# A change to a kernel

A Trainium2 kernel in Tile. Each change is traced through the code before it is run; then its result is given, and at the end why.

## The inputs

From the reference program:

~~~python
kernel_name = 'mk_adj_preln_d4_adj_512_17d222'
~~~

The reference program's inputs, by name, type and shape:

~~~text
x: float32 [128, 64, 512]
adj: float32 [128, 64, 64]
nodemask: float32 [128, 64]
L0_gnn_Wqk: float32 [512, 1024]
L0_gnn_Wv: float32 [512, 512]
L1_gnn_Wq_w: float32 [512, 512]
L1_gnn_Wq_b: float32 [512]
L1_gnn_Wk_w: float32 [512, 512]
L1_gnn_Wk_b: float32 [512]
L1_gnn_Wv_w: float32 [512, 512]
L1_gnn_Wv_b: float32 [512]
L2_gnn_Wq: float32 [512, 512]
L2_gnn_bq: float32 [512]
L2_gnn_Wk: float32 [512, 512]
L2_gnn_bk: float32 [512]
L2_gnn_Wv: float32 [512, 512]
L2_gnn_bv: float32 [512]
L2_gnn_Wo: float32 [512, 512]
L2_gnn_bo: float32 [512]
L3_gnn_Wv: float32 [512, 512]
L3_gnn_bv: float32 [512]
L3_gnn_aw: float32 [1024, 1]
L3_gnn_ab: float32 [1]
L3_gnn_Wk: float32 [3, 512, 512]
L3_gnn_bk: float32 [3, 512]
~~~

## The kernel

This version passes the check below.

~~~python
from contextlib import ExitStack
import concourse.bass as bass
import concourse.tile as tile
from concourse import mybir
from concourse.masks import make_identity
from concourse._compat import with_exitstack
FP = mybir.dt.float32
AF = mybir.ActivationFunctionType
ALU = mybir.AluOpType
AX = mybir.AxisListType
P = 128
N = 64
D = 512
K = D // P
H = 8
TT = 2
T = TT * P
EPS = 1e-5
@with_exitstack
def kernel_body(ctx: ExitStack, tc: tile.TileContext, a: dict, out: bass.AP):
    nc = tc.nc
    x_d, adj_d, adjT_d = a["x"], a["adj"], a["adjT"]
    n_tok = x_d.shape[0]
    n_blk = n_tok // T
    const = ctx.enter_context(tc.tile_pool(name="const", bufs=1))
    wpool = ctx.enter_context(tc.tile_pool(name="weights", bufs=1))
    big = ctx.enter_context(tc.tile_pool(name="big", bufs=2))
    med = ctx.enter_context(tc.tile_pool(name="med", bufs=3))
    small = ctx.enter_context(tc.tile_pool(name="small", bufs=4))
    ps_tr = ctx.enter_context(tc.tile_pool(name="ps_tr", bufs=2, space=bass.MemoryType.PSUM))
    ps_mm = ctx.enter_context(tc.tile_pool(name="ps_mm", bufs=3, space=bass.MemoryType.PSUM))
    ps_sc = ctx.enter_context(tc.tile_pool(name="ps_sc", bufs=2, space=bass.MemoryType.PSUM))
    ps_sm = ctx.enter_context(tc.tile_pool(name="ps_sm", bufs=1, space=bass.MemoryType.PSUM))
    def load(b: int):
        x = big.tile([P, TT, D], FP, tag="x", name=f"x_{b}", bufs=3)
        nc.sync.dma_start(x, x_d[b * T : (b + 1) * T, :].rearrange("(t p) d -> p t d", p=P))
        adj = med.tile([P, TT, N], FP, tag="adj", name=f"adj_{b}")
        nc.sync.dma_start(adj, adj_d[b * T : (b + 1) * T, :].rearrange("(t p) j -> p t j", p=P))
        adjT = med.tile([P, TT, N], FP, tag="adjT", name=f"adjT_{b}")
        nc.sync.dma_start(adjT, adjT_d[b * T : (b + 1) * T, :].rearrange("(t p) j -> p t j", p=P))
        return x, adj, adjT
    first = load(0)
    def weight(name: str, cols: int, engine):
        w = wpool.tile([P, K, cols], FP, tag=name, name=name)
        engine.dma_start(w, a[name].rearrange("(k p) o -> p k o", p=P))
        return w
    def column(name: str):
        c = const.tile([P, K], FP, tag=name, name=name)
        nc.scalar.dma_start(c, a[name])
        return c
    def row(name: str):
        r = const.tile([P, D], FP, tag=name, name=name)
        nc.scalar.dma_start(r, a[name].to_broadcast([P, D]))
        return r
    places = {"q": "L3_Wk2", "k": "L2_Wo", "qT": "L3_Wk0", "kT": "L3_Wk1"}
    def factor(ap, which: str, layer: int):
        w = wpool.tile([P, K, D], FP, tag=places[which], name=f"{which}_{layer}")
        nc.scalar.dma_start(w, ap.rearrange("(k p) o -> p k o", p=P))
        return w
    f0 = [factor(a["L0_Wqk"][:, i * D : (i + 1) * D], c, 0) for i, c in enumerate("qk")]
    w0v = weight("L0_Wv", D, nc.scalar)
    mcol = const.tile([P, n_tok // P], FP, tag="mcol", name="mcol")
    nc.scalar.dma_start(mcol, a["maskcol"])
    b1q, b1k, b1v = column("L1_bq"), column("L1_bk"), row("L1_bv")
    w1v = weight("L1_Wv", D, nc.scalar)
    b2q, b2k, b2v, b2o = column("L2_bq"), column("L2_bk"), row("L2_bv"), row("L2_bo")
    w2q, w2k, w2v = (weight(f"L2_W{c}", D, nc.scalar) for c in "qkv")
    ident = const.tile([P, P], FP, tag="ident", name="ident")
    make_identity(nc, ident)
    ones_bd = const.tile([P, P], FP, tag="ones_bd", name="ones_bd")
    nc.gpsimd.memset(ones_bd, 0.0)
    eye = const.tile([P, N], FP, tag="eye", name="eye")
    for g in range(2):
        h = slice(g * N, (g + 1) * N)
        nc.vector.memset(ones_bd[h, h], 1.0)
        nc.vector.tensor_copy(eye[h, :], ident[h, h])
    neghalf = const.tile([P, TT], FP, tag="neghalf", name="neghalf")
    nc.gpsimd.memset(neghalf, -0.5)
    msc = const.tile([P, n_tok // P], FP, tag="msc", name="msc")
    nc.vector.tensor_scalar(msc, mcol, float(D) ** -0.5, None, ALU.mult)
    n_bd = 4
    bds = []
    for i in range(n_bd):
        e = const.tile([P, TT, P], FP, tag=f"bd{i}", name=f"bd{i}")
        nc.gpsimd.memset(e, 0.0)
        bds.append(e)
    pbds = []
    for i in range(2):
        e = const.tile([P, TT, H // 2, P], FP, tag=f"pbd{i}", name=f"pbd{i}")
        nc.gpsimd.memset(e, 0.0)
        pbds.append(e)
    turn = [0]
    def next_bd():
        turn[0] += 1
        return bds[turn[0] % n_bd]
    def norm_T(x, name: str):
        stats = small.tile([P, TT, 6], FP, tag="stats", name=f"stats_{name}")
        mv = small.tile([P, TT, 2], FP, tag="mv", name=f"mv_{name}")
        for t in range(TT):
            nc.vector.bn_stats(stats[:, t, :], x[:, t, :])
            nc.vector.bn_aggr(mv[:, t, :], stats[:, t, :])
        ve = small.tile([P, TT], FP, tag="ve", name=f"ve_{name}")
        nc.vector.tensor_scalar(ve, mv[:, :, 1], EPS, None, ALU.add)
        rstd = small.tile([P, TT], FP, tag="rstd", name=f"rstd_{name}")
        nc.gpsimd.tensor_tensor(rstd, ve, neghalf, ALU.pow)
        nmr = small.tile([P, TT], FP, tag="nmr", name=f"nmr_{name}")
        nc.vector.scalar_tensor_tensor(nmr, mv[:, :, 0], -1.0, rstd, ALU.mult, ALU.mult)
        hT = big.tile([P, K, T], FP, tag="hT", name=f"hT_{name}")
        hs = []
        for t in range(TT):
            h = med.tile([P, D], FP, tag="h", name=f"h_{name}_{t}", bufs=6)
            hs.append(h)
            nc.scalar.activation(
                h, x[:, t, :], AF.Relu, bias=nmr[:, t : t + 1], scale=rstd[:, t : t + 1]
            )
            pt = ps_tr.tile([P, K, P], FP, tag="tr", name=f"tr_{name}_{t}")
            for k in range(K):
                nc.tensor.transpose(pt[:, k, :], h[:, k * P : (k + 1) * P], ident)
            nc.vector.tensor_copy(hT[:, :, t * P : (t + 1) * P], pt)
        return hs, hT
    def project_T(hT, w, col0: int, bias, tag: str, name: str):
        y = big.tile([P, K, T], FP, tag=tag, name=f"{tag}_{name}")
        per = D // T
        for m0 in range(0, K, per):
            pm = ps_mm.tile([P, per, T], FP, tag="mm", name=f"pm_{tag}_{name}_{m0}")
            for i in range(per):
                c = col0 + (m0 + i) * P
                for k in range(K):
                    nc.tensor.matmul(
                        pm[:, i, :], w[:, k, c : c + P], hT[:, k, :],
                        start=(k == 0), stop=(k == K - 1),
                    )
            ys = y[:, m0 : m0 + per, :]
            if bias is None:
                nc.scalar.copy(ys, pm)
            else:
                for i in range(per):
                    nc.scalar.activation(
                        ys[:, i, :], pm[:, i, :], AF.Identity,
                        bias=bias[:, m0 + i : m0 + i + 1],
                    )
        return y
    def project(hT, w, t: int, name: str, stop: bool = True):
        pm = ps_mm.tile([P, D], FP, tag="mm", name=f"pm_{name}_{t}")
        for k in range(K):
            nc.tensor.matmul(
                pm, hT[:, k, t * P : (t + 1) * P], w[:, k, :],
                start=(k == 0), stop=stop and k == K - 1,
            )
        return pm
    def products(uT, vT, name: str):
        ps = ps_sc.tile([P, TT, N], FP, tag="sc", name=f"sc_{name}")
        for t in range(TT):
            for g in range(2):
                c = slice(t * P + g * N, t * P + (g + 1) * N)
                for k in range(K):
                    nc.tensor.matmul(
                        ps[g * N : (g + 1) * N, t, :], uT[:, k, c], vT[:, k, c],
                        start=(k == 0), stop=(k == K - 1),
                    )
        return ps
    def graph_sums(e, cols: int, name: str):
        ps = ps_sm.tile([P, cols], FP, tag="sm", name=f"sm_{name}")
        nc.tensor.matmul(ps, ones_bd, e, start=True, stop=True)
        return ps
    def normalised_bd(e, eps: float, name: str):
        den = graph_sums(e.rearrange("p t i -> p (t i)"), TT * N, name)
        r = small.tile([P, TT, N], FP, tag="r", name=f"r_{name}", bufs=2)
        rf = r.rearrange("p t i -> p (t i)")
        if eps:
            nc.vector.tensor_scalar(rf, den, eps, None, ALU.add)
            nc.vector.reciprocal(rf, rf)
        else:
            nc.vector.reciprocal(rf, den)
        bd = next_bd()
        for g in range(2):
            h = slice(g * N, (g + 1) * N)
            nc.vector.tensor_tensor(bd[h, :, h], e[h], r[h], ALU.mult)
        return bd
    def transposed(w, which: str, layer: int):
        wT = wpool.tile([P, K, D], FP, tag=places[f"{which}T"], name=f"{which}T_{layer}")
        for m in range(K):
            pt = ps_tr.tile([P, K, P], FP, tag="tr", name=f"tw_{which}{layer}_{m}")
            for k in range(K):
                nc.tensor.transpose(pt[:, k, :], w[:, k, m * P : (m + 1) * P], ident)
            nc.vector.tensor_copy(wT[:, m, :], pt.rearrange("p k i -> p (k i)"))
        return wT
    def folded(aT, bT, layer: int):
        m = wpool.tile([P, K, D], FP, tag=f"fold{layer}", name=f"fold{layer}")
        for i in range(K):
            pm = ps_mm.tile([P, D], FP, tag="mm", name=f"pf_{layer}_{i}")
            for k in range(K):
                nc.tensor.matmul(
                    pm, aT[:, k, i * P : (i + 1) * P], bT[:, k, :],
                    start=(k == 0), stop=(k == K - 1),
                )
            nc.scalar.copy(m[:, i, :], pm)
        return m
    made0, made1 = [], []
    def setup0():
        qT, kT = (transposed(w, c, 0) for w, c in zip(f0, "qk"))
        return (folded(qT, kT, 0),)
    def setup1():
        qT, kT = (transposed(factor(a[f"L1_W{c}"], c, 1), c, 1) for c in "qk")
        m = folded(kT, qT, 1)
        pu = ps_sm.tile([P, K], FP, tag="sm", name="pu1")
        for i in range(K):
            for k in range(K):
                nc.tensor.matmul(
                    pu[:, i : i + 1], qT[:, k, i * P : (i + 1) * P], b1k[:, k : k + 1],
                    start=(k == 0), stop=(k == K - 1),
                )
        u = const.tile([P, K], FP, tag="u1", name="u1")
        nc.vector.tensor_copy(u, pu)
        bqr = med.tile([P, K, P], FP, tag="pT", name="bqr", bufs=2)
        nc.vector.tensor_copy(bqr, b1q.unsqueeze(2).to_broadcast([P, K, P]))
        pc = ps_mm.tile([P, D], FP, tag="mm", name="pc1")
        for k in range(K):
            nc.tensor.matmul(pc, bqr[:, k, :], kT[:, k, :], start=(k == 0), stop=(k == K - 1))
        c = const.tile([P, D], FP, tag="c1", name="c1")
        nc.scalar.copy(c, pc)
        pd = ps_sm.tile([P, 1], FP, tag="sm", name="pd1")
        for k in range(K):
            nc.tensor.matmul(
                pd, bqr[:, k, :], b1k[:, k : k + 1], start=(k == 0), stop=(k == K - 1)
            )
        d = const.tile([P, 1], FP, tag="d1", name="d1")
        nc.vector.tensor_copy(d, pd)
        return m, u, c, d, weight("L2_Wo", D, nc.scalar), [
            weight(f"L3_Wk{i}", D, nc.scalar) for i in range(3)
        ]
    def layer0(b: int, x, adjT):
        hs, hT = norm_T(x, f"0_{b}")
        if not made0:
            made0.extend(setup0())
        (m0,) = made0
        bd = next_bd()
        for g in range(2):
            h = slice(g * N, (g + 1) * N)
            nc.gpsimd.tensor_tensor(
                bd[h, :, h],
                adjT[h],
                mcol[h, b * TT : (b + 1) * TT].unsqueeze(2).to_broadcast([N, TT, N]),
                ALU.mult,
            )
        w = small.tile([P, TT], FP, tag="w", name=f"w_{b}")
        for t in range(TT):
            pa = ps_mm.tile([P, D], FP, tag="mm", name=f"pa_{b}_{t}")
            nc.tensor.matmul(pa, bd[:, t, :], hs[t], start=True, stop=True)
            agg = med.tile([P, D], FP, tag="agg", name=f"agg_{b}_{t}", bufs=2)
            nc.scalar.copy(agg, pa)
            pg = project(hT, m0, t, f"g0_{b}")
            nc.vector.scalar_tensor_tensor(
                agg, pg, msc[:, b * TT + t : b * TT + t + 1], agg, ALU.mult, ALU.mult,
                accum_out=w[:, t : t + 1],
            )
        wd = small.tile([P, TT, N], FP, tag="e", name=f"wd_{b}")
        nc.vector.tensor_tensor(
            wd,
            eye.unsqueeze(1).to_broadcast([P, TT, N]),
            w.unsqueeze(2).to_broadcast([P, TT, N]),
            ALU.mult,
        )
        wrow = graph_sums(wd.rearrange("p t i -> p (t i)"), TT * N, f"w_{b}")
        mx = small.tile([P, TT], FP, tag="mx0", name=f"mx0_{b}")
        nc.vector.tensor_reduce(
            mx, wrow.rearrange("p (t i) -> p t i", t=TT), AX.X, ALU.max
        )
        nc.vector.tensor_tensor(w, w, mx, ALU.subtract)
        ex = small.tile([P, TT], FP, tag="ex", name=f"ex_{b}")
        nc.scalar.activation(ex, w, AF.Exp)
        tot = graph_sums(ex, TT, f"t_{b}")
        att = small.tile([P, TT], FP, tag="att", name=f"att_{b}")
        nc.vector.reciprocal(att, tot)
        nc.vector.tensor_tensor(att, att, ex, ALU.mult)
        for t in range(TT):
            pv = project(hT, w0v, t, f"v0_{b}")
            nc.vector.scalar_tensor_tensor(
                x[:, t, :], pv, att[:, t : t + 1], x[:, t, :], ALU.mult, ALU.add
            )
    def values(hT, w, bias, name: str):
        v = big.tile([P, TT, D], FP, tag="v", name=f"v_{name}")
        for t in range(TT):
            pv = project(hT, w, t, f"v_{name}")
            nc.vector.tensor_tensor(v[:, t, :], pv, bias, ALU.add)
        return v
    def layer1(b: int, x, adjT):
        hs, hT = norm_T(x, f"1_{b}")
        if not made1:
            made1.extend(setup1())
        m1, u1, c1, d1 = made1[:4]
        gT = project_T(hT, m1, 0, u1, "qT", f"1_{b}")
        be = small.tile([P, TT], FP, tag="be", name=f"be_{b}")
        for t in range(TT):
            hc = med.tile([P, D], FP, tag="agg", name=f"hc_{b}_{t}", bufs=2)
            nc.vector.scalar_tensor_tensor(
                hc, hs[t], 1.0, c1, ALU.mult, ALU.mult, accum_out=be[:, t : t + 1]
            )
        nc.vector.tensor_scalar(be, be, d1, None, ALU.add)
        s = products(gT, hT, f"1_{b}")
        v = values(hT, w1v, b1v, f"1_{b}")
        e = small.tile([P, TT, N], FP, tag="e", name=f"e1_{b}")
        for t in range(TT):
            nc.scalar.activation(e[:, t, :], s[:, t, :], AF.Exp, bias=be[:, t : t + 1])
        nc.vector.tensor_tensor(e, e, adjT, ALU.mult)
        bd = normalised_bd(e, 0.0, f"1_{b}")
        for t in range(TT):
            po = ps_mm.tile([P, D], FP, tag="mm", name=f"po1_{b}_{t}")
            nc.tensor.matmul(po, bd[:, t, :], v[:, t, :], start=True, stop=True)
            nc.vector.tensor_tensor(x[:, t, :], po, x[:, t, :], ALU.add)
    def layer2(b: int, x, adj):
        hq = H // 2
        _, hT = norm_T(x, f"2_{b}")
        qT = project_T(hT, w2q, 0, b2q, "qT", f"2_{b}")
        kT = project_T(hT, w2k, 0, b2k, "kT", f"2_{b}")
        ss = [
            ps_sc.tile([P, TT, hq, N], FP, tag="sc", name=f"s2_{b}_{par}") for par in range(2)
        ]
        for t in range(TT):
            for c in range(hq):
                for g in range(2):
                    tok = slice(t * P + g * N, t * P + (g + 1) * N)
                    for par in range(2):
                        f = slice(par * N, (par + 1) * N)
                        nc.tensor.matmul(
                            ss[par][g * N : (g + 1) * N, t, c, :],
                            qT[f, c, tok], kT[f, c, tok],
                            start=True, stop=True,
                        )
        v = values(hT, w2v, b2v, f"2_{b}")
        for t in range(TT):
            nc.gpsimd.tensor_tensor(x[:, t, :], x[:, t, :], b2o, ALU.add)
        for par in range(2):
            e = med.tile([P, TT, hq, N], FP, tag="e2", name=f"e2_{b}_{par}", bufs=2)
            nc.vector.tensor_tensor(
                e, ss[par], adj.unsqueeze(2).to_broadcast([P, TT, hq, N]), ALU.mult
            )
            mx = small.tile([P, TT, hq], FP, tag="mx2", name=f"mx2_{b}_{par}")
            nc.vector.tensor_reduce(mx, e, AX.X, ALU.max)
            nc.vector.tensor_tensor(
                e, e, mx.unsqueeze(3).to_broadcast([P, TT, hq, N]), ALU.subtract
            )
            nc.scalar.activation(e, e, AF.Exp, scale=0.25)
            r = small.tile([P, TT, hq], FP, tag="r2", name=f"r2_{b}_{par}")
            nc.vector.tensor_reduce(r, e, AX.X, ALU.add)
            nc.vector.reciprocal(r, r)
            for g in range(2):
                h = slice(g * N, (g + 1) * N)
                nc.gpsimd.tensor_tensor(
                    pbds[par][h, :, :, h],
                    e[h],
                    r[h].unsqueeze(3).to_broadcast([N, TT, hq, N]),
                    ALU.mult,
                )
        w2o = made1[4]
        cT = big.tile([P, K, T], FP, tag="hT", name=f"cT_{b}")
        for t in range(TT):
            pc = ps_mm.tile([P, hq, P], FP, tag="mm", name=f"pc_{b}_{t}")
            for par in range(2):
                pt = ps_tr.tile([P, hq, P], FP, tag="tr", name=f"tr2_{b}_{t}_{par}")
                for c in range(hq):
                    nc.tensor.transpose(pt[:, c, :], pbds[par][:, t, c, :], ident)
                pT = med.tile([P, hq, P], FP, tag="pT", name=f"pT_{b}_{t}_{par}", bufs=2)
                nc.scalar.copy(pT, pt)
                for c in range(hq):
                    f = (2 * c + par) * N
                    nc.tensor.matmul(
                        pc[par * N : (par + 1) * N, c, :],
                        v[:, t, f : f + N], pT[:, c, :],
                        start=True, stop=True,
                    )
            nc.scalar.copy(cT[:, :, t * P : (t + 1) * P], pc)
        for t in range(TT):
            po = project(cT, w2o, t, f"o2_{b}")
            nc.vector.tensor_tensor(x[:, t, :], po, x[:, t, :], ALU.add)
    def setup3():
        aw = const.tile([P, K, 2], FP, tag="aw", name="aw")
        nc.sync.dma_start(aw, a["L3_aw"])
        bv = const.tile([P, K], FP, tag="bv3", name="bv3")
        nc.sync.dma_start(bv, a["L3_bv"])
        ab = const.tile([P, 1], FP, tag="ab", name="ab")
        nc.sync.dma_start(ab, a["L3_ab"].to_broadcast([P, 1]))
        halves = []
        for i in range(2):
            w = big.tile([P, K // 2, D], FP, tag="v", name=f"w3vT_{i}")
            nc.sync.dma_start(
                w,
                a["L3_WvT"][i * D // 2 : (i + 1) * D // 2, :].rearrange("(k p) o -> p k o", p=P),
            )
            halves.append(w)
        pu = ps_sm.tile([P, K, 2], FP, tag="sm", name="pu")
        for m in range(K):
            for k in range(K):
                nc.tensor.matmul(
                    pu[:, m, :],
                    halves[k // 2][:, k % 2, m * P : (m + 1) * P],
                    aw[:, k, :],
                    start=(k == 0), stop=(k == K - 1),
                )
        u = const.tile([P, K, 2], FP, tag="u", name="u")
        nc.vector.tensor_copy(u, pu)
        ui = const.tile([P, K, P], FP, tag="ui", name="ui")
        nc.vector.tensor_copy(ui, u[:, :, 1:2].to_broadcast([P, K, P]))
        bvr = med.tile([P, K, P], FP, tag="pT", name="bvr", bufs=2)
        nc.vector.tensor_copy(bvr, bv.unsqueeze(2).to_broadcast([P, K, P]))
        pc = ps_sm.tile([P, 2], FP, tag="sm", name="pc3")
        for k in range(K):
            nc.tensor.matmul(pc, bvr[:, k, :], aw[:, k, :], start=(k == 0), stop=(k == K - 1))
        cc = small.tile([P, 2], FP, tag="cc", name="cc", bufs=1)
        nc.vector.tensor_copy(cc, pc)
        c3 = const.tile([P, 1], FP, tag="c3", name="c3")
        nc.vector.tensor_tensor(c3, cc[:, 0:1], cc[:, 1:2], ALU.add)
        nc.vector.tensor_tensor(c3, c3, ab, ALU.add)
        bs = const.tile([P, D], FP, tag="bs", name="bs")
        nc.sync.dma_start(bs, a["L3_bk"][0:1, :].to_broadcast([P, D]))
        for i in range(1, 3):
            bi = med.tile([P, D], FP, tag="agg", name=f"bk{i}", bufs=2)
            nc.sync.dma_start(bi, a["L3_bk"][i : i + 1, :].to_broadcast([P, D]))
            nc.gpsimd.tensor_tensor(bs, bs, bi, ALU.add)
        return u, ui, c3, bs
    made3 = []
    def layer3(b: int, x, adjT):
        _, hT = norm_T(x, f"3_{b}")
        if not made3:
            made3.extend(setup3())
        u, ui, c3, bs = made3
        w3 = made1[5]
        pj = ps_sm.tile([P, TT], FP, tag="sm", name=f"pj_{b}")
        for t in range(TT):
            for k in range(K):
                nc.tensor.matmul(
                    pj[:, t : t + 1], hT[:, k, t * P : (t + 1) * P], u[:, k, 0:1],
                    start=(k == 0), stop=(k == K - 1),
                )
        sj = small.tile([P, TT], FP, tag="sj", name=f"sj_{b}")
        nc.vector.tensor_scalar(sj, pj, c3, None, ALU.add)
        pi = ps_sc.tile([P, TT, P], FP, tag="sc", name=f"pi_{b}")
        for k in range(K):
            nc.tensor.matmul(
                pi.rearrange("p t i -> p (t i)"), ui[:, k, :], hT[:, k, :],
                start=(k == 0), stop=(k == K - 1),
            )
        z = small.tile([P, TT, N], FP, tag="e", name=f"z_{b}")
        for g in range(2):
            h = slice(g * N, (g + 1) * N)
            nc.vector.tensor_tensor(
                z[h], pi[h, :, h], sj[h].unsqueeze(2).to_broadcast([N, TT, N]), ALU.add
            )
        e = small.tile([P, TT, N], FP, tag="e", name=f"e3_{b}")
        nc.vector.scalar_tensor_tensor(e, z, 0.2, z, ALU.mult, ALU.max)
        nc.scalar.activation(e, e, AF.Exp)
        nc.vector.tensor_tensor(e, e, adjT, ALU.mult)
        bd = normalised_bd(e, 1e-12, f"3_{b}")
        y = [None] * TT
        for i in (2, 1, 0):
            for t in range(TT):
                pm = project(hT, w3[i], t, f"y{i}_{b}", stop=(i == 2))
                if i < 2:
                    nc.tensor.matmul(pm, bd[:, t, :], y[t], start=False, stop=True)
                y[t] = med.tile([P, D], FP, tag="y", name=f"y{i}_{b}_{t}", bufs=4)
                if i:
                    nc.scalar.copy(y[t], pm)
                else:
                    nc.vector.tensor_tensor(y[t], pm, bs, ALU.add)
        for t in range(TT):
            nc.vector.scalar_tensor_tensor(
                x[:, t, :], y[t], 0.0, x[:, t, :], ALU.max, ALU.add
            )
        nc.sync.dma_start(out[b * T : (b + 1) * T, :].rearrange("(t p) d -> p t d", p=P), x)
    for b0 in range(0, n_blk, 2):
        pair = [(b, first if b == 0 else load(b)) for b in (b0, b0 + 1)]
        for b, (x, adj, adjT) in pair:
            layer0(b, x, adjT)
        for b, (x, adj, adjT) in pair:
            layer1(b, x, adjT)
        for b, (x, adj, adjT) in pair:
            layer2(b, x, adj)
        for b, (x, adj, adjT) in pair:
            layer3(b, x, adjT)
def _laid_out(i):
    def column(b):
        return b.reshape(K, P).T
    x = i["x"]
    g, n, d = x.shape
    return {
        "x": x.reshape(g * n, d),
        "adj": i["adj"].reshape(g * n, n),
        "adjT": i["adj"].transpose(0, 2, 1).reshape(g * n, n),
        "nodemask": i["nodemask"],
        "maskcol": i["nodemask"].reshape(g * n // P, P).T,
        "L0_Wqk": i["L0_gnn_Wqk"],
        "L0_Wv": i["L0_gnn_Wv"],
        "L1_Wq": i["L1_gnn_Wq_w"].T,
        "L1_Wk": i["L1_gnn_Wk_w"].T,
        "L1_Wv": i["L1_gnn_Wv_w"].T,
        "L1_bq": column(i["L1_gnn_Wq_b"]),
        "L1_bk": column(i["L1_gnn_Wk_b"]),
        "L1_bv": i["L1_gnn_Wv_b"].reshape(1, D),
        "L2_Wq": i["L2_gnn_Wq"].T,
        "L2_Wk": i["L2_gnn_Wk"].T,
        "L2_Wv": i["L2_gnn_Wv"].T,
        "L2_Wo": i["L2_gnn_Wo"].T,
        "L2_bq": column(i["L2_gnn_bq"]),
        "L2_bk": column(i["L2_gnn_bk"]),
        "L2_bv": i["L2_gnn_bv"].reshape(1, D),
        "L2_bo": i["L2_gnn_bo"].reshape(1, D),
        "L3_WvT": i["L3_gnn_Wv"].T,
        "L3_bv": column(i["L3_gnn_bv"]),
        "L3_aw": i["L3_gnn_aw"].reshape(2, K, P).transpose(2, 1, 0),
        "L3_ab": i["L3_gnn_ab"].reshape(1, 1),
        "L3_Wk0": i["L3_gnn_Wk"][0],
        "L3_Wk1": i["L3_gnn_Wk"][1],
        "L3_Wk2": i["L3_gnn_Wk"][2],
        "L3_bk": i["L3_gnn_bk"],
    }
def kernel(**inputs):
    import numpy as _np
    import concourse.bacc as _bacc
    import concourse.tile as _tile
    from concourse import mybir as _mybir
    from concourse.bass_utils import run_bass_kernel_spmd as _run
    nc = _bacc.Bacc("TRN2", target_bir_lowering=False, num_devices=1)
    arrays, args = {}, {}
    for name, v in _laid_out({k: _np.asarray(v) for k, v in inputs.items()}).items():
        v = _np.ascontiguousarray(v)
        arrays[f"in_{name}_dram"] = v
        args[name] = nc.dram_tensor(
            f"in_{name}_dram", v.shape, _mybir.dt.from_np(v.dtype), kind="ExternalInput"
        ).ap()
    shape = inputs["x"].shape
    out = nc.dram_tensor("out_0_dram", (shape[0] * shape[1], shape[2]), FP, kind="ExternalOutput").ap()
    with _tile.TileContext(nc) as tc:
        kernel_body(tc, args, out)
    r = _run(nc, [arrays], core_ids=[0])
    return r.results[0]["out_0_dram"].reshape(shape)
~~~

## The check

Each version is built for the chip and then run in the instruction-level simulator with its race detector on. The run must end, and the outputs must be finite and agree with the reference within bounds. A version can fail by a data race, a semaphore race, a deadlock, NaN or inf, wrong values, a read of memory that it has not written, or a refusal by the build. The simulator fills memory that was never written with NaN and refuses most reads of bytes that still belong to an earlier tile. Tile gives a tile its slot at its first write; tiles of one tag take their slots in the order in which the code first writes them, while other ready work may be reordered; a deadlock over slots is found when the kernel is built.

## Change 1, to the kernel above

~~~diff
--- before.py
+++ after.py
@@ -29,16 +29,18 @@
     small = ctx.enter_context(tc.tile_pool(name="small", bufs=4))
     ps_tr = ctx.enter_context(tc.tile_pool(name="ps_tr", bufs=2, space=bass.MemoryType.PSUM))
     ps_mm = ctx.enter_context(tc.tile_pool(name="ps_mm", bufs=3, space=bass.MemoryType.PSUM))
-    ps_sc = ctx.enter_context(tc.tile_pool(name="ps_sc", bufs=2, space=bass.MemoryType.PSUM))
+    ps_sc = ctx.enter_context(tc.tile_pool(name="ps_sc", bufs=1, space=bass.MemoryType.PSUM))
     ps_sm = ctx.enter_context(tc.tile_pool(name="ps_sm", bufs=1, space=bass.MemoryType.PSUM))
     def load(b: int):
         x = big.tile([P, TT, D], FP, tag="x", name=f"x_{b}", bufs=3)
         nc.sync.dma_start(x, x_d[b * T : (b + 1) * T, :].rearrange("(t p) d -> p t d", p=P))
-        adj = med.tile([P, TT, N], FP, tag="adj", name=f"adj_{b}")
-        nc.sync.dma_start(adj, adj_d[b * T : (b + 1) * T, :].rearrange("(t p) j -> p t j", p=P))
+        adjq = med.tile([P, TT, 2, N], FP, tag="adjq", name=f"adjq_{b}")
+        aq = adj_d[b * T : (b + 1) * T, :].rearrange("(t g q) j -> q t g j", g=2, q=N)
+        for g in range(2):
+            nc.sync.dma_start(adjq[g * N : (g + 1) * N], aq)
         adjT = med.tile([P, TT, N], FP, tag="adjT", name=f"adjT_{b}")
         nc.sync.dma_start(adjT, adjT_d[b * T : (b + 1) * T, :].rearrange("(t p) j -> p t j", p=P))
-        return x, adj, adjT
+        return x, adjq, adjT
     first = load(0)
     def weight(name: str, cols: int, engine):
         w = wpool.tile([P, K, cols], FP, tag=name, name=name)
@@ -84,11 +86,6 @@
         e = const.tile([P, TT, P], FP, tag=f"bd{i}", name=f"bd{i}")
         nc.gpsimd.memset(e, 0.0)
         bds.append(e)
-    pbds = []
-    for i in range(2):
-        e = const.tile([P, TT, H // 2, P], FP, tag=f"pbd{i}", name=f"pbd{i}")
-        nc.gpsimd.memset(e, 0.0)
-        pbds.append(e)
     turn = [0]
     def next_bd():
         turn[0] += 1
@@ -212,7 +209,7 @@
                 )
         u = const.tile([P, K], FP, tag="u1", name="u1")
         nc.vector.tensor_copy(u, pu)
-        bqr = med.tile([P, K, P], FP, tag="pT", name="bqr", bufs=2)
+        bqr = med.tile([P, K, P], FP, tag="pT", name="bqr", bufs=3)
         nc.vector.tensor_copy(bqr, b1q.unsqueeze(2).to_broadcast([P, K, P]))
         pc = ps_mm.tile([P, D], FP, tag="mm", name="pc1")
         for k in range(K):
@@ -308,14 +305,12 @@
             po = ps_mm.tile([P, D], FP, tag="mm", name=f"po1_{b}_{t}")
             nc.tensor.matmul(po, bd[:, t, :], v[:, t, :], start=True, stop=True)
             nc.vector.tensor_tensor(x[:, t, :], po, x[:, t, :], ALU.add)
-    def layer2(b: int, x, adj):
+    def layer2(b: int, x, adjq):
         hq = H // 2
         _, hT = norm_T(x, f"2_{b}")
         qT = project_T(hT, w2q, 0, b2q, "qT", f"2_{b}")
         kT = project_T(hT, w2k, 0, b2k, "kT", f"2_{b}")
-        ss = [
-            ps_sc.tile([P, TT, hq, N], FP, tag="sc", name=f"s2_{b}_{par}") for par in range(2)
-        ]
+        ss = ps_sc.tile([P, TT, hq, 2, N], FP, tag="sc", name=f"s2_{b}")
         for t in range(TT):
             for c in range(hq):
                 for g in range(2):
@@ -323,53 +318,55 @@
                     for par in range(2):
                         f = slice(par * N, (par + 1) * N)
                         nc.tensor.matmul(
-                            ss[par][g * N : (g + 1) * N, t, c, :],
-                            qT[f, c, tok], kT[f, c, tok],
+                            ss[f, t, c, g, :], qT[f, c, tok], kT[f, c, tok],
                             start=True, stop=True,
                         )
         v = values(hT, w2v, b2v, f"2_{b}")
         for t in range(TT):
             nc.gpsimd.tensor_tensor(x[:, t, :], x[:, t, :], b2o, ALU.add)
-        for par in range(2):
-            e = med.tile([P, TT, hq, N], FP, tag="e2", name=f"e2_{b}_{par}", bufs=2)
+        pTs = []
+        for t in range(TT):
+            e = med.tile([P, hq, 2, N], FP, tag="e2", name=f"e2_{b}_{t}", bufs=3)
             nc.vector.tensor_tensor(
-                e, ss[par], adj.unsqueeze(2).to_broadcast([P, TT, hq, N]), ALU.mult
-            )
-            mx = small.tile([P, TT, hq], FP, tag="mx2", name=f"mx2_{b}_{par}")
+                e, ss[:, t], adjq[:, t].unsqueeze(1).to_broadcast([P, hq, 2, N]), ALU.mult
+            )
+            mx = small.tile([P, hq, 2], FP, tag="mx2", name=f"mx2_{b}_{t}")
             nc.vector.tensor_reduce(mx, e, AX.X, ALU.max)
             nc.vector.tensor_tensor(
-                e, e, mx.unsqueeze(3).to_broadcast([P, TT, hq, N]), ALU.subtract
+                e, e, mx.unsqueeze(3).to_broadcast([P, hq, 2, N]), ALU.subtract
             )
             nc.scalar.activation(e, e, AF.Exp, scale=0.25)
-            r = small.tile([P, TT, hq], FP, tag="r2", name=f"r2_{b}_{par}")
+            r = small.tile([P, hq, 2], FP, tag="r2", name=f"r2_{b}_{t}")
             nc.vector.tensor_reduce(r, e, AX.X, ALU.add)
             nc.vector.reciprocal(r, r)
-            for g in range(2):
-                h = slice(g * N, (g + 1) * N)
-                nc.gpsimd.tensor_tensor(
-                    pbds[par][h, :, :, h],
-                    e[h],
-                    r[h].unsqueeze(3).to_broadcast([N, TT, hq, N]),
-                    ALU.mult,
+            nc.gpsimd.tensor_tensor(
+                e, e, r.unsqueeze(3).to_broadcast([P, hq, 2, N]), ALU.mult
+            )
+            pt = ps_tr.tile([P, hq, P], FP, tag="tr", name=f"tr2_{b}_{t}")
+            for c in range(hq):
+                nc.tensor.transpose(
+                    pt[:, c, :], e[:, c].rearrange("p g j -> p (g j)"), ident
                 )
+            pT = med.tile([P, hq, P], FP, tag="pT", name=f"pT_{b}_{t}", bufs=3)
+            nc.scalar.copy(pT, pt)
+            pTs.append(pT)
+        pcs = ps_sc.tile([P, 2, hq, TT, N], FP, tag="sc", name=f"pc_{b}")
+        for t in range(TT):
+            for c in range(hq):
+                for par in range(2):
+                    f = (2 * c + par) * N
+                    for g in range(2):
+                        h = slice(g * N, (g + 1) * N)
+                        nc.tensor.matmul(
+                            pcs[par * N : (par + 1) * N, g, c, t, :],
+                            v[h, t, f : f + N], pTs[t][h, c, par * N : (par + 1) * N],
+                            start=True, stop=True,
+                        )
+        cT = big.tile([P, K, T], FP, tag="hT", name=f"cT_{b}")
+        cg = cT.rearrange("p c (t g q) -> p c t g q", t=TT, g=2)
+        for g in range(2):
+            nc.scalar.copy(cg[:, :, :, g, :], pcs[:, g])
         w2o = made1[4]
-        cT = big.tile([P, K, T], FP, tag="hT", name=f"cT_{b}")
-        for t in range(TT):
-            pc = ps_mm.tile([P, hq, P], FP, tag="mm", name=f"pc_{b}_{t}")
-            for par in range(2):
-                pt = ps_tr.tile([P, hq, P], FP, tag="tr", name=f"tr2_{b}_{t}_{par}")
-                for c in range(hq):
-                    nc.tensor.transpose(pt[:, c, :], pbds[par][:, t, c, :], ident)
-                pT = med.tile([P, hq, P], FP, tag="pT", name=f"pT_{b}_{t}_{par}", bufs=2)
-                nc.scalar.copy(pT, pt)
-                for c in range(hq):
-                    f = (2 * c + par) * N
-                    nc.tensor.matmul(
-                        pc[par * N : (par + 1) * N, c, :],
-                        v[:, t, f : f + N], pT[:, c, :],
-                        start=True, stop=True,
-                    )
-            nc.scalar.copy(cT[:, :, t * P : (t + 1) * P], pc)
         for t in range(TT):
             po = project(cT, w2o, t, f"o2_{b}")
             nc.vector.tensor_tensor(x[:, t, :], po, x[:, t, :], ALU.add)
@@ -388,20 +385,20 @@
                 a["L3_WvT"][i * D // 2 : (i + 1) * D // 2, :].rearrange("(k p) o -> p k o", p=P),
             )
             halves.append(w)
-        pu = ps_sm.tile([P, K, 2], FP, tag="sm", name="pu")
-        for m in range(K):
+        us = []
+        for s in range(2):
+            awr = med.tile([P, K, P], FP, tag="pT", name=f"awr{s}", bufs=3)
+            nc.vector.tensor_copy(awr, aw[:, :, s : s + 1].to_broadcast([P, K, P]))
+            pu = ps_mm.tile([P, D], FP, tag="mm", name=f"pu{s}")
             for k in range(K):
                 nc.tensor.matmul(
-                    pu[:, m, :],
-                    halves[k // 2][:, k % 2, m * P : (m + 1) * P],
-                    aw[:, k, :],
+                    pu, awr[:, k, :], halves[k // 2][:, k % 2, :],
                     start=(k == 0), stop=(k == K - 1),
                 )
-        u = const.tile([P, K, 2], FP, tag="u", name="u")
-        nc.vector.tensor_copy(u, pu)
-        ui = const.tile([P, K, P], FP, tag="ui", name="ui")
-        nc.vector.tensor_copy(ui, u[:, :, 1:2].to_broadcast([P, K, P]))
-        bvr = med.tile([P, K, P], FP, tag="pT", name="bvr", bufs=2)
+            u = const.tile([P, D], FP, tag=f"u{s}", name=f"u{s}")
+            nc.scalar.copy(u, pu)
+            us.append(u)
+        bvr = med.tile([P, K, P], FP, tag="pT", name="bvr", bufs=3)
         nc.vector.tensor_copy(bvr, bv.unsqueeze(2).to_broadcast([P, K, P]))
         pc = ps_sm.tile([P, 2], FP, tag="sm", name="pc3")
         for k in range(K):
@@ -417,35 +414,39 @@
             bi = med.tile([P, D], FP, tag="agg", name=f"bk{i}", bufs=2)
             nc.sync.dma_start(bi, a["L3_bk"][i : i + 1, :].to_broadcast([P, D]))
             nc.gpsimd.tensor_tensor(bs, bs, bi, ALU.add)
-        return u, ui, c3, bs
+        return us, c3, bs
     made3 = []
     def layer3(b: int, x, adjT):
-        _, hT = norm_T(x, f"3_{b}")
+        hs, hT = norm_T(x, f"3_{b}")
         if not made3:
             made3.extend(setup3())
-        u, ui, c3, bs = made3
+        us, c3, bs = made3
         w3 = made1[5]
-        pj = ps_sm.tile([P, TT], FP, tag="sm", name=f"pj_{b}")
-        for t in range(TT):
-            for k in range(K):
-                nc.tensor.matmul(
-                    pj[:, t : t + 1], hT[:, k, t * P : (t + 1) * P], u[:, k, 0:1],
-                    start=(k == 0), stop=(k == K - 1),
+        sij = small.tile([P, 2, TT], FP, tag="sij", name=f"sij_{b}")
+        for s in (1, 0):
+            for t in range(TT):
+                hu = med.tile([P, D], FP, tag="agg", name=f"hu_{b}_{s}_{t}", bufs=2)
+                nc.vector.scalar_tensor_tensor(
+                    hu, hs[t], 1.0, us[s], ALU.mult, ALU.mult,
+                    accum_out=sij[:, s, t : t + 1],
                 )
+        di = small.tile([P, TT, N], FP, tag="e", name=f"di_{b}")
+        nc.vector.tensor_tensor(
+            di,
+            eye.unsqueeze(1).to_broadcast([P, TT, N]),
+            sij[:, 1, :].unsqueeze(2).to_broadcast([P, TT, N]),
+            ALU.mult,
+        )
+        pi = graph_sums(di.rearrange("p t i -> p (t i)"), TT * N, f"i_{b}")
         sj = small.tile([P, TT], FP, tag="sj", name=f"sj_{b}")
-        nc.vector.tensor_scalar(sj, pj, c3, None, ALU.add)
-        pi = ps_sc.tile([P, TT, P], FP, tag="sc", name=f"pi_{b}")
-        for k in range(K):
-            nc.tensor.matmul(
-                pi.rearrange("p t i -> p (t i)"), ui[:, k, :], hT[:, k, :],
-                start=(k == 0), stop=(k == K - 1),
-            )
+        nc.vector.tensor_scalar(sj, sij[:, 0, :], c3, None, ALU.add)
         z = small.tile([P, TT, N], FP, tag="e", name=f"z_{b}")
-        for g in range(2):
-            h = slice(g * N, (g + 1) * N)
-            nc.vector.tensor_tensor(
-                z[h], pi[h, :, h], sj[h].unsqueeze(2).to_broadcast([N, TT, N]), ALU.add
-            )
+        nc.vector.tensor_tensor(
+            z,
+            pi.rearrange("p (t i) -> p t i", t=TT),
+            sj.unsqueeze(2).to_broadcast([P, TT, N]),
+            ALU.add,
+        )
         e = small.tile([P, TT, N], FP, tag="e", name=f"e3_{b}")
         nc.vector.scalar_tensor_tensor(e, z, 0.2, z, ALU.mult, ALU.max)
         nc.scalar.activation(e, e, AF.Exp)
@@ -469,13 +470,13 @@
         nc.sync.dma_start(out[b * T : (b + 1) * T, :].rearrange("(t p) d -> p t d", p=P), x)
     for b0 in range(0, n_blk, 2):
         pair = [(b, first if b == 0 else load(b)) for b in (b0, b0 + 1)]
-        for b, (x, adj, adjT) in pair:
+        for b, (x, adjq, adjT) in pair:
             layer0(b, x, adjT)
-        for b, (x, adj, adjT) in pair:
+        for b, (x, adjq, adjT) in pair:
             layer1(b, x, adjT)
-        for b, (x, adj, adjT) in pair:
-            layer2(b, x, adj)
-        for b, (x, adj, adjT) in pair:
+        for b, (x, adjq, adjT) in pair:
+            layer2(b, x, adjq)
+        for b, (x, adjq, adjT) in pair:
             layer3(b, x, adjT)
 def _laid_out(i):
     def column(b):
~~~

### Trace

1. The diff in order.
- `ps_sc`: bufs 2 to 1. In `load`, `adj` [P,TT,N] becomes `adjq` [P,TT,2,N], filled by two DMAs.
- `pbds` and their memsets go. Tag `pT` goes from 2 to 3 bufs at every use (`bqr`, `pT`, `awr`, `bvr`).
- `layer2`: one `ss` [P,TT,hq,2,N] in tag `sc`. The softmax runs per t, the transpose is taken straight from `e`, `pcs` [P,2,hq,TT,N] is also in `sc`, and `cT` is filled by two copies. Tag `e2` gets 3 bufs.
- `setup3`: `us`, two [P,D] tiles, from `awr` and `pu` (tag `mm`), replaces `u` and `ui`.
- `layer3`: `hs` is kept. `sij`, `hu` (tag `agg`), `di` (tag `e`) and a `graph_sums` replace `pj` and the `pi` matmuls in `sc`.
- The driver loop renames `adj` to `adjq`.

2. PSUM banks. `tr` is 4*128 fp32 = 2 KiB, two slots: 2 banks. `mm` is 512 fp32, three slots: 3. `sm`: 1. `sc` is now sized by `ss`: 2*4*2*64 = 1024 fp32 = 4 KiB = 2 banks, one slot: 2. The sum is 8 of 8, so it fits.
Bank straddling: `ss[f, t, c, g, :]` starts at t*512 + c*128 + g*64, so the last start inside a bank is 448, plus 64 = 512. `pcs[.., g, c, t, :]` starts at g*512 + c*128 + t*64, the same bound. No matmul crosses a bank. The new `pu` is exactly 512 columns.

3. SBUF. Per partition, `adjq` adds 3*512 = 1536 B, `e2` 2048, `pT` 2048 and `us` 4096. Gone are `ui` (2048) and `pbds` (2*4096 = 8192). Apart from small padded tiles the net is about -512 B. No space fault.

4. `adjq`. `aq` has "(t g q) j -> q t g j" with g=2, q=64: 256 rows give t=2. Partition block 0 and block 1 each receive the same data, so adjq[par*64+q, t, g, j] = adj[t*128+g*64+q, j]. All 128 partitions are written before use. Rows of j stay contiguous at 64 elements, and t and g combine into one step of 64 rows. Shapes agree: [64,2,2,64] on both sides.

5. Scores. For par=0, c=0, g=0, t=0: lhsT is `qT[0:64, 0, 0:64]`, rhs `kT[0:64, 0, 0:64]`, out `ss[0:64, 0, 0, 0, :]`, a 64x64 block, query on partitions and key on columns. For t=1, c=3, g=1, par=1: features 64:128 of chunk 3 (head 7), tokens 192:256, out partitions 64:128. So partition par*64+q holds head 2c+par, matching `adjq`. Every (t,c,g,par) is written, hence all 1024 columns on all partitions.
`start=True` on each matmul clears bits of the bank in its quadrants, but each block is a complete single matmul and data bytes stay. Nothing is lost.

6. Do row tiles collide in `ss`? Before, par chose the bank and g the output half. Now the par=0 and par=1 matmuls, issued back to back, use row tiles 0 and 64 and write the same bank t. The Trainium skill's PSUM page quotes a vendor rule that different row tiles may not access one bank at the same time, and measures the error for two row tiles in one bank × quadrant.
Here `ss[f, ...]` ties output partitions to par: row tile 0 writes quadrants 0-1, row tile 64 writes quadrants 2-3. The same page says separate partitions of a bank are separate RAMs, and that different quadrants of one bank ran clean for pairs of different engines. The measured collision condition is therefore not met, while the broad vendor wording would be. Tile adds only queue order between two TensorE writes. This stays an open risk, dependent on how finely the detector looks.

7. Do row tiles collide in `pcs`? `v[h, t, f:f+N]` and `pTs[t][h, c, ...]` both start at g*64, so the row tile is g. The output bank is also g, since [P,2,hq,TT,N] has g outermost at 512 fp32. Rows g=0 and g=1 write the same quadrants but different banks. Inside a bank only column tiles par differ, with one row tile. Closed.

8. Softmax per t. `ss[:, t]` is [P,hq,2,N], `adjq[:, t].unsqueeze(1)` broadcasts over hq. VectorE takes one PSUM input. `mx` and `r` are [P,hq,2], reduced over j, and broadcast back on the last axis. After subtracting the maximum each sum is at least 1, so the reciprocal is finite. GpSimd multiplies `e` in place in SBUF, with identical input and output patterns, before the transposes, which Tile orders. Zero padding by `pbds` is no longer needed.

9. Context product. Transposing e[:, c] as (g j) gives pT[g*64+j, c, par*64+q]. For t=1, c=3, par=1, g=1: v rows 64:128, columns f = 7*64 = 448 to 512, times pT[64:128, 3, 64:128] gives out[d,q] = sum over j of v[j,d] times P[q,j], at partitions 64:128. Then `cg[:, :, :, g, :]` takes [P,4,2,64] from `pcs[:, g]`: channel c*128+par*64+d, token t*128+g*64+q. That is the former `cT` layout; two copies fill it wholly.

10. Can the single `sc` slot deadlock? Within `layer2` the order is ss_0, pcs_0, ss_1, pcs_1. `pcs_0` needs `ss_0` released; its last reader is the t=1 multiply, which needs only `adjq` and an `e2` slot (3 bufs). The multiply does not need `pcs`. `ss_1` needs the two `cg` copies, whose target `cT` takes an `hT` slot. Sequence hT_2_0, cT_0, hT_2_1, cT_1 over two slots: cT_0 takes the slot before hT_2_0, hT_2_1 then takes hT_2_0's, whose readers end at `values`. No cycle. Two `pTs` are held at once out of three slots.

11. `setup3`. pu[p, m] = sum over k and row of aw[row,k,s] * WvT[k*128+row, m], with `halves[k // 2][:, k % 2, :]` as rhs of 512 columns. This equals the old `u` value, now repeated on every partition. The `awr0`, `awr1`, `bvr` tiles take three `pT` slots; layer2's are finished by then. `halves` takes two `v` slots, free once both blocks' `pcs` matmuls end.

12. `layer3`. `accum_out=sij[:, s, t:t+1]` sums hs[t]*us[s] over D: s=0 is the former `pj`, s=1 the former `pi`. All four columns are written before `di` and `sj`. With `eye[p,i]` = 1 where p mod 64 = i, `ones_bd` sums each graph: pi[p, t*64+i] = sij of token i of p's graph. Adding `sj` per partition gives the old `z[h]` blocks. `pi` in the one `sm` slot is read by `z` before `den` is written there. `di`, `z`, `e3` use three of four `e` slots. `hu` is write-only, so its `agg` slot frees at once. `hs` holds two of six `h` slots per block, and its readers wait on `us`, which waits on no later `h`.

13. Weighing. Layouts, heads, tokens, banks and slots agree, and every byte read has a writer. The riskiest new access is the pair of row tiles in one bank of `ss`; `ss[f, t, c, g, :]` keeps them in disjoint quadrants, outside the measured collision. The forecast is a pass, with a PSUM bank conflict as the leading alternative.

Verdict before the run: it passes the check (chance of passing: 76 in 100).

### Result

The version deadlocked.

~~~text
DeadlockException: Deadlock detected!
Tile x_3_1388 (needed by I-1389, InstDMACopy from kernel.py::36) is waiting for a slot of tag 'x' of pool 'big' (bufs=3); all of that tag's slots are held by x_0_82, x_1_143, x_2_1381.
Tile adjT_3_1393 (needed by I-1394, InstDMACopy from kernel.py::42) is waiting for a slot of tag 'adjT' of pool 'med' (bufs=3); all of that tag's slots are held by adjT_0_87, adjT_1_148, adjT_2_1386.
Tile adjq_5_2390 (needed by I-2391, InstDMACopy from kernel.py::40) is waiting for a slot of tag 'adjq' of pool 'med' (bufs=3); all of that tag's slots are held by adjq_2_1383, adjq_3_1390, adjq_4_2383.
Tile u1_1176 (needed by I-1177, InstTensorCopy from kernel.py::399) is waiting for a slot of tag 'u1' (without tag= or offset=, a tile's tag is its name) of pool 'const' (bufs=1); all of that tag's slots are held by u1_506.
Tile pm_y0_0_0_1256 (needed by I-1257, InstMatmult from kernel.py::143) is waiting for a slot of tag 'mm' of pool 'ps_mm' (bufs=3); all of that tag's slots are held by pm_y1_0_0_1240, pm_y1_0_1_1248, pu1_1171.
Tile hT_0_2_1407 (needed by I-1415, InstTensorCopy from kernel.py::116) is waiting for a slot of tag 'hT' of pool 'big' (bufs=2); all of that tag's slots are held by hT_3_0_1133, hT_3_1_1287.
If the tiles on a line above must be live at the same time, raise bufs= for their tag or give some of them another tag.
  line 533, in kernel: with _tile.TileContext(nc) as tc:
~~~

## Trying a fix

The message says that `u1_1176`, written by an InstTensorCopy, waits for tag 'u1' of pool 'const' (bufs=1), held by `u1_506`. In `setup1`, `u = const.tile([P, K], FP, tag="u1", name="u1")` keeps the query bias column that every block's `layer1` reads. The change's `tag=f"u{s}"` in `setup3` yields "u1" again at s=1. The old tile stays live until the last block's `layer1`, but x_3 waits for a slot held by x_0, x_1 and x_2, and x_0 is freed only after `layer3` of block 0 has read `us[1]`. That closes the cycle; `pu1_1171` keeps its 'mm' slot meanwhile. Both vectors must live together, so each needs its own slot. Renaming the new pair is smallest; raising bufs would also enlarge the small slot. No other new tag repeats a live constant's tag.

~~~diff
--- before.py
+++ after.py
@@ -396,5 +396,5 @@
                     start=(k == 0), stop=(k == K - 1),
                 )
-            u = const.tile([P, D], FP, tag=f"u{s}", name=f"u{s}")
+            u = const.tile([P, D], FP, tag=f"u3_{s}", name=f"u3_{s}")
             nc.scalar.copy(u, pu)
             us.append(u)
~~~

Tags 'u3_0' and 'u3_1' are used nowhere else, so `us[1]` gets its slot at once and block 0 can finish and free x_0. The separate small 'u1' slot costs only a padded few bytes, against roughly 198 of 208 KiB by a rough count. The other waits in the message follow from the cycle. The simulator has not yet run, so the two row tiles in one bank of `ss` remain the main risk; their quadrants are disjoint, which favours a pass. Chance of passing: 85 in 100.

The patched version passed the check.

The run confirms that separate tags let the build finish and that the outputs agree; the patched version was not run on a chip. The patch cures the fault for the check, adds no order and gives up only a little padded space. Renaming the tag in `setup1` would do as well. One phrase is false: `u1` is no "query bias column"; its matmuls multiply `qT` by `b1k`, the key bias.

## Why change 1 failed

By the Tile rules, tiles of one tag share its slots, and a slot passes to the next tile only after the last use, read or write, of the tile that holds it. In a pool with bufs=1, two tiles that both stay in use across blocks can therefore not share a tag, unless their own bufs= gives it a second slot. Before the change `setup3` used the tags `u` and `ui`, which nothing else in `const` has.

On a chip. The build stops while the instructions are being ordered, so no program exists and nothing reaches a chip.

The trace in hindsight. Step 11 went wrong. It checked the value of `pu` and counted the `pT` and `v` slots, but never wrote out `tag=f"u{s}"` for s = 0 and 1, though `tag="u1", name="u1"` is printed in `setup1`.

Step 12 closed the `h` slots with "its readers wait on `us`, which waits on no later `h`". That is false: `us[1]` waits for a tile that later `layer1` calls still read, and those calls need new `h` tiles from `norm_T`. Step 13 carries the miss on: its statement that slots agree is false for tag `u1`.

The concern of step 6, row tiles in one bank of `ss`, remains in the patched version, which passed the check.

To carry over. When a change adds a tile whose tag is formatted in a loop, write out every resulting tag and search the same pool for it. Where that tag has only one slot, a match with a tile that later iterations still read holds back the new tile's first write until those reads are done. It is a deadlock when those reads in turn wait, directly or through other slots, for work that needs the new tile.
